# A change to a kernel

A Trainium2 kernel in raw Bass. Each change is traced through the code before it is run; then its result is given, and at the end why.

## The inputs

The reference program's inputs, by name, type and shape:

~~~text
L0_attn_h: float32 [32, 256, 128]
L0_attn_Wl: float32 [128, 128]
L0_attn_Wr: float32 [128, 128]
L0_attn_att_l: float32 [1, 16]
L0_attn_att_r: float32 [1, 16]
L0_attn_Wf: float32 [128, 128]
L0_attn_ln_gamma: float32 [128]
L0_attn_ln_beta: float32 [128]
L0_ffn_w_gate: float32 [352, 128]
L0_ffn_w_up: float32 [352, 128]
L0_ffn_w_down: float32 [128, 352]
L1_attn_Wqkv_w: float32 [384, 128]
L1_attn_Wqkv_b: float32 [384]
L1_attn_out_w: float32 [128, 128]
L1_attn_out_b: float32 [128]
L1_attn_distance_decay: float32 [1]
L1_ffn_wg: float32 [8, 128]
L1_ffn_bg: float32 [8]
L1_ffn_Wgate: float32 [8, 512, 128]
L1_ffn_Wup: float32 [8, 512, 128]
L1_ffn_Wdown: float32 [8, 128, 512]
~~~

## The kernel

This version passes the check below. Parts that the changes do not touch are left out, as marked.

~~~python
import concourse.bass as bass
from concourse import mybir
from contextlib import ExitStack
F32 = mybir.dt.float32
BF16 = mybir.dt.bfloat16
I32 = mybir.dt.int32
U32 = mybir.dt.uint32
ALU = mybir.AluOpType
ACT = mybir.ActivationFunctionType
X = mybir.AxisListType.X
P = 128
LN_EPS = 1e-5
BANK = 512
class Count:
    def __init__(self, sem):
        self.sem, self.base, self.n, self.per, self.rounds, self.it = sem, 0, 0, 0, 0, None
    def mark(self, ins):
        ins.then_inc(self.sem, 1)
        self.n += 1
    def enter(self, it, per, rounds):
        self.base, self.n, self.it, self.per, self.rounds = self.base + self.n, 0, it, per, rounds
    def leave(self):
        assert self.n == self.per, (self.sem, self.n, self.per)
        self.base, self.n, self.it = self.base + self.per * self.rounds, 0, None
    def value(self):
        v = self.base + self.n
        return v if self.it is None else self.it * self.per + v
def build(nc, h, w_lr_t, att, wf_t, ln_gamma, ln_beta, w_gate_up, w_down, w_qkv_t, qk_bias, v_bias,
          w_out_t, out_bias, distance_decay, wg_t, bg, w_gate_t, w_up_t, w_down_t, out, stage=99, dbg=None):
    TOK, D = h.shape
    NT = TOK // P
    NB = NT // 2
    S = 2 * P
    H0, HD0 = 8, 16
    H1, HD1 = 16, 8
    FI = w_down.shape[1]
    BLK = 16
# ... lines 38 to 41 left out
    with ctx:
        def sb(name, shape, dt=F32):
            return ctx.enter_context(nc.sbuf_tensor(name, shape, dt))
        def sem(name):
            return ctx.enter_context(nc.semaphore(name))
        bank = [ctx.enter_context(nc.psum_tensor(f"bank{i}", [P, BANK], F32)) for i in range(8)]
        x = sb("x", [P, NT * D])
        y = sb("y", [P, (NT + 2) * D])
        ident = sb("ident", [P, P])
# ... lines 51 to 58 left out
        def ln_finish(dve, done, var_ready, std_ready, n, mean=mean, rstd=rstd):
            dve.wait_ge(done.sem, done.value())
# ... lines 61 to 63 left out
            dve.wait_ge(done.sem, done.value())
            done.mark(dve.tensor_scalar(mean[:, :], ln_a[:, :], 0.5, None, ALU.mult))
            done.mark(dve.scalar_tensor_tensor(ln_b[:, :], ln_b[:, :], 0.25, ln_b[:, :], ALU.mult, ALU.mult))
            dve.wait_ge(done.sem, done.value())
            dve.scalar_tensor_tensor(ln_a[:, :], rstd[:, :], 1.0 / D, ln_b[:, :], ALU.mult,
                                     ALU.add).then_inc(var_ready, 1)
            dve.wait_ge(std_ready, n)
            done.mark(dve.reciprocal(rstd[:, :], ln_b[:, :]))
            dve.wait_ge(done.sem, done.value())
        def ln_sqrt(act, var_ready, std_ready, n):
            act.wait_ge(var_ready, n)
            act.activation(ln_b[:, :], ln_a[:, :], ACT.Sqrt, bias=eps[:, 0:1]).then_inc(std_ready, 1)
# ... lines 76 to 78 left out
        def sb0(name, shape, dt=F32):
            return l0.enter_context(nc.sbuf_tensor(name, shape, dt))
# ... lines 81 to 88 left out
        DC = -(-FI // P)
# ... lines 90 to 99 left out
        XCH = 4 if NT % 8 == 0 else 1
# ... lines 101 to 109 left out
        def fp4_steps(dve, done, src, amax, scale, inv, t1, t2, dst, nblk, last=None):
            s3, a3, b3, o3 = (v.rearrange("p (n k) -> p n k", k=BLK) for v in (src, t1, t2, dst))
            done.mark(dve.tensor_reduce(amax, s3, X, ALU.max, apply_absolute_value=True))
            dve.wait_ge(done.sem, done.value())
            done.mark(dve.tensor_scalar(scale, amax, 1.0 / 6.0, 1e-12, ALU.mult, ALU.max))
            dve.wait_ge(done.sem, done.value())
            done.mark(dve.reciprocal(inv, scale))
            dve.wait_ge(done.sem, done.value())
            done.mark(dve.tensor_scalar(inv, inv, 1.0 - 2.0 ** -22, None, ALU.mult))
            dve.wait_ge(done.sem, done.value())
            done.mark(dve.tensor_tensor(a3, s3, inv.unsqueeze(2).broadcast_to((P, nblk, BLK)), ALU.mult))
            dve.wait_ge(done.sem, done.value())
            done.mark(dve.tensor_scalar(t2.bitcast(I32), t1.bitcast(I32), 0x7F800000, None, ALU.bitwise_and))
            dve.wait_ge(done.sem, done.value())
            done.mark(dve.tensor_scalar(t2, t2, 1.0, 1.5 * 2.0 ** 22, ALU.max, ALU.mult))
            dve.wait_ge(done.sem, done.value())
            done.mark(dve.tensor_tensor(t1, t1, t2, ALU.add))
            dve.wait_ge(done.sem, done.value())
            done.mark(dve.tensor_tensor(t1, t1, t2, ALU.subtract))
            dve.wait_ge(done.sem, done.value())
            done.mark(dve.tensor_tensor(o3, a3, scale.unsqueeze(2).broadcast_to((P, nblk, BLK)), ALU.mult))
        with nc.Block() as block:
            @block.sync
            def _(sp):
# ... lines 134 to 138 left out
                step = NT // XCH
# ... lines 140 to 144 left out
                sp.dma_start(att_sb[:, :], att.broadcast_to((P, 2 * D))).then_inc(w_loaded, 16)
                sp.dma_start(wf[:, :], wf_t).then_inc(w_loaded, 16)
                sp.dma_start(gamma[:, :], ln_gamma.broadcast_to((P, D))).then_inc(w_loaded, 16)
                sp.dma_start(beta[:, :], ln_beta.broadcast_to((P, D))).then_inc(w_loaded, 16)
                sp.wait_ge(w_loaded, 80)
            @block.gpsimd
            def _(pool):
                pool.memset(w_nat[:, (GUT - 1) * D:GUT * D], 0.0).then_inc(pad_zeroed, 1)
                pool.memset(ident[:, :], 0.0).then_inc(ident_zeroed, 1)
# ... lines 154 to 159 left out
            def _(dve):
# ... lines 161 to 163 left out
                step = NT // XCH
# ... lines 165 to 174 left out
            def _(act):
                act.wait_ge(consts_ready, 3)
                for c in range(3):
                    act.wait_ge(wT_ready, c + 1)
                    if c < 2:
                        act.activation(wgu[:, c * 3 * P:(c + 1) * 3 * P], bank[c][:, 0:3 * P],
                                       ACT.Copy).then_inc(wT_copied, 1)
                    else:
                        act.activation(wdn[:, 0:(DC - 1) * D], bank[2][:, 0:(DC - 1) * D], ACT.Copy)
                        act.activation(wdn[0:DR, (DC - 1) * D:DC * D], bank[2][0:DR, (DC - 1) * D:DC * D],
                                       ACT.Copy).then_inc(wT_copied, 1)
                ln_sqrt(act, var_ready, std_ready, 1)
            @block.tensor
            def _(pe):
# ... lines 189 to 200 left out
        RU = 4 if NB % 4 == 0 else 2
        RDS = NB // RU
        xn = [sb0(f"xn{j}", [P, S]) for j in range(RU)]
# ... lines 204 to 209 left out
        def norm_tiles(dve, t0, dst, src=None, mu=None, rs=None):
            src, mu, rs = src or x, mu or mean, rs or rstd
            for k in range(2):
                ins = dve.tensor_scalar(dst[:, k * D:(k + 1) * D], src[:, bass.ds((t0 + k) * D, D)],
                                        mu[:, bass.ds(t0 + k, 1)], rs[:, bass.ds(t0 + k, 1)],
                                        ALU.subtract, ALU.mult)
            return ins
        with nc.Block() as block:
            @block.vector
            def _(dve):
                dve.sem_inc(scored, 1)
                with dve.Fori(0, RDS) as it:
                    for j in range(RU):
                        norm_tiles(dve, (it * RU + j) * 2, xn[j]).then_inc(xn_ready, 1)
# ... lines 224 to 227 left out
                    for j in range(RU):
                        dve.wait_ge(weighted, it * RU + j + 1)
                        dve.tensor_reduce(s_all[:, bass.ds((it * RU + j) * 4 * H0, 4 * H0)],
                                          ff[j][:, :].rearrange("p (g k) -> p g k", k=HD0), X,
                                          ALU.add).then_inc(scored, 1)
            @block.gpsimd
            def _(pool):
# ... lines 235 to 241 left out
            def _(act):
                act.sem_inc(ff_ready, 1)
                with act.Fori(0, RDS) as it:
                    for j in range(RU):
                        act.wait_ge(xnT_ready, it * RU + j + 1)
                        act.activation(xnT[j][:, :], bank[j][:, 0:S], ACT.Copy).then_inc(xnT_copied, 1)
                    for j in range(RU):
# ... lines 249 to 253 left out
                        act.activation(ff[j][:, :], bank[4 + j][:, :], ACT.Copy).then_inc(ff_ready, 1)
            @block.tensor
            def _(pe):
# ... lines 257 to 270 left out
        CH = min(P, NB * H0)
# ... lines 272 to 291 left out
        with nc.Block() as block:
            @block.tensor
            def _(pe):
# ... lines 295 to 308 left out
            def _(dve):
# ... lines 310 to 312 left out
                for c in range(NCH):
                    ins = dve.tensor_reduce(mx[0:CH, c:c + 1], bank[c][0:CH, 0:S], X, ALU.max)
                smx.mark(ins)
                dve.wait_ge(smx.sem, smx.value())
# ... lines 317 to 321 left out
                dve.wait_ge(smx.sem, smx.value())
                for k in range(2):
                    smx.mark(dve.tensor_tensor(tiles(srm[:, :])[:, :, k, :], s_v[:, :, k, 1, :], by_batch(m_bc[:, :]), ALU.subtract))
                for k in range(2):
                    smx.mark(dve.tensor_tensor(tiles(rowmax[:, :])[:, :, k, :], s_v[:, :, k, 0, :], by_batch(m_bc[:, :]), ALU.add))
                dve.wait_ge(smx.sem, smx.value())
                for k in range(2):
                    smx.mark(dve.tensor_tensor(tiles(a_all[:, :])[:, :, k, :], s_v[:, :, k, 0, :], by_batch(m_bc[:, :]), ALU.add))
                dve.wait_ge(smx.sem, smx.value())
                smx.mark(dve.tensor_tensor(a_all[:, :], a_all[:, :], rowmax[:, :], ALU.subtract))
                dve.wait_ge(z_ready, 1)
                smx.mark(dve.tensor_copy(den[:, :], bank[5][:, 0:HT]))
                dve.wait_ge(smx.sem, smx.value())
                smx.mark(dve.tensor_tensor(by_batch(z_all[:, :]), tiles(den[:, :])[:, :, 0, :], tiles(den[:, :])[:, :, 1, :], ALU.add))
                dve.wait_ge(smx.sem, smx.value())
# ... lines 337 to 339 left out
                dve.wait_ge(smx.sem, smx.value())
                smx.mark(dve.reciprocal(den[:, :], den[:, :]))
                dve.wait_ge(smx.sem, smx.value())
                smx.mark(dve.tensor_tensor(w_all[:, :], a_all[:, :], den[:, :], ALU.mult))
            @block.scalar
            def _(act):
# ... lines 346 to 351 left out
        mean2 = sb0("mean2", [P, NT])
        rstd2 = sb0("rstd2", [P, NT])
# ... lines 354 to 357 left out
        with nc.Block() as block:
            @block.gpsimd
            def _(pool):
                with pool.Fori(0, RDS) as it:
                    pool.wait_ge(ctx_ready, it * RU + 1)
                    for j in range(RU):
                        n = it * RU + j
                        pool.tensor_tensor(ef[j][:, :].rearrange("p (g k) -> p g k", k=HD0),
                                           y[:, bass.ds(n * S, S)].rearrange("p (g k) -> p g k", k=HD0),
                                           e_all[:, bass.ds(n * 2 * H0, 2 * H0)].unsqueeze(2).broadcast_to((P, 2 * H0, HD0)),
                                           ALU.mult).then_inc(ef_ready, 1)
            @block.tensor
            def _(pe):
                pe.sem_inc(ctx_ready, 1)
                with pe.Fori(0, RDS) as it:
# ... lines 373 to 379 left out
                    for j in range(RU):
                        pe.wait_ge(hsa_ready, it * RU + j + 1)
                        for k in range(2):
                            mm = pe.transpose(bank[4 + j][:, k * P:(k + 1) * P], hsa[j][:, k * D:(k + 1) * D], ident[:, :])
# ... lines 384 to 391 left out
            def _(act):
                with act.Fori(0, RDS) as it:
                    for j in range(RU):
                        act.wait_ge(hsaT_ready, it * RU + j + 1)
                        act.activation(ff[j][:, S:2 * S], bank[4 + j][:, 0:S], ACT.Copy).then_inc(hsaT_copied, 1)
                ln_sqrt(act, var_ready, std_ready, 2)
            @block.vector
            def _(dve):
                dve.sem_inc(att_sum, 1)
                with dve.Fori(0, RDS) as it:
                    stat2.enter(it, 2 * RU, RDS)
                    for j in range(RU):
                        norm_tiles(dve, (it * RU + j) * 2, xn[j]).then_inc(xn_again, 1)
                    for j in range(RU):
                        n = it * RU + j
                        dve.wait_ge(ctx_ready, n + 2)
                        for k in range(2):
                            ins = dve.tensor_tensor(hsa[j][:, k * D:(k + 1) * D].rearrange("p (h c) -> p h c", h=H0),
                                                    bank[j][:, 0:D].rearrange("p (h c) -> p h c", h=H0),
                                                    w_all[:, bass.ds((n * 2 + k) * H0, H0)].unsqueeze(2)
                                                    .broadcast_to((P, H0, HD0)), ALU.mult)
                        ins.then_inc(hsa_ready, 1)
                    for j in range(RU):
                        n = it * RU + j
                        dve.wait_ge(fh_ready, n + 1)
                        dve.wait_ge(xn_again, n + 1)
                        dve.tensor_tensor(y[:, bass.ds(n * S, S)], bank[4 + j][:, S:2 * S], xn[j][:, :],
                                          ALU.add).then_inc(att_sum, 1)
                    for j in range(RU):
                        n = it * RU + j
                        dve.wait_ge(att_sum, n + 2)
                        for k in range(2):
                            stat2.mark(dve.bn_stats(stats[:, bass.ds((n * 2 + k) * 6, 6)],
                                                    y[:, bass.ds((n * 2 + k) * D, D)]))
                stat2.leave()
                ln_finish(dve, stat2, var_ready, std_ready, 2, mean2, rstd2)
        if stage == 1:
            dsem = sem("dsem")
            with nc.Block() as block:
                @block.sync
                def _(sp):
                    sp.dma_start(out.rearrange("(t p) d -> p t d", p=P), y[:, 0:NT * D].rearrange("p (t d) -> p t d", d=D)).then_inc(dsem, 16)
                    sp.wait_ge(dsem, 16)
            l0.close()
            return
# ... lines 437 to 465 stand in the diff
                lambda: dve.reciprocal(inv, scale),
                lambda: dve.tensor_scalar(inv, inv, 1.0 - 2.0 ** -22, None, ALU.mult),
                lambda: dve.tensor_tensor(a3, s3, inv.unsqueeze(2).broadcast_to((P, nblk, BLK)), ALU.mult),
                lambda: dve.tensor_scalar(t2.bitcast(I32), t1.bitcast(I32), 0x7F800000, None, ALU.bitwise_and),
# ... lines 470 to 607 stand in the diff
                @block.sync
                def _(sp):
                    sp.dma_start(out.rearrange("(t p) d -> p t d", p=P), x[:, :].rearrange("p (t d) -> p t d", d=D)).then_inc(dsem, 16)
                    sp.wait_ge(dsem, 16)
            l0.close()
            return
        l0.close()
        RG = TOK + P
        TILES = (2 * TOK + NE * (P - 1)) // P
        TAIL = -(-(TILES - 4 * NB) // 4)
        TT = 4 * (NB + TAIL)
        DUMMY = NE * RG
        x_rows = nc.dram_tensor("moe_x_rows", [DUMMY + P, D], F32).ap()
        y_rows = nc.dram_tensor("moe_y_rows", [TT * P, D], F32).ap()
        parts_dram = nc.dram_tensor("qk_parts", [2, D, 3, 2, S], BF16).ap()
        wgm = sb("wgm", [P, NE * HID])
        wum = sb("wum", [P, NE * HID])
        wdm = sb("wdm", [P, NE * HID])
        wqkv = sb("wqkv", [P, 3 * D])
        wo = sb("wo", [P, D])
        qkb = sb("qkb", [P, 2])
        vb = sb("vb", [P, D])
        ob = sb("ob", [P, D])
        wgt = sb("wgt", [P, NE])
        bgb = sb("bgb", [P, NE])
        dd = sb("dd", [P, 1])
        decay = sb("decay", [P, 2 * S])
        w1 = sb("w1", [P, NT])
        w2 = sb("w2", [P, NT])
        slot1 = sb("slot1", [P, NT], U32)
        slot2 = sb("slot2", [P, NT], U32)
        table = sb("table", [P, 2 * TT], I32)
        back1 = sb("back1", [P, NT], U32)
        back2 = sb("back2", [P, NT], U32)
        w1_loaded = [sem(f"l1_loaded{i}") for i in range(2)]
        rt = ExitStack()
        def sbr(name, shape, dt=F32):
            return rt.enter_context(nc.sbuf_tensor(name, shape, dt))
        xnR = [sbr(f"xnR{j}", [P, S]) for j in range(RU)]
        xnR_in = [sbr(f"xnR_in{j}", [P, S]) for j in range(RU)]
        tri = sbr("tri", [P, P])
        zero_tile = sbr("zero_tile", [P, D])
        NL = NT * NE
# ... lines 651 to 659 left out
        m1, m2, mu_ = sbr("m1", [P, NT]), sbr("m2", [P, NT]), sbr("mu_", [P, NT])
# ... lines 661 to 668 left out
        et, first, trow, tcol = (sbr(f"tt{i}", [P, TT]) for i in range(4))
        slotf = sbr("slotf", [P, NT])
# ... lines 671 to 678 left out
        with nc.Block() as block:
            @block.sync
            def _(sp):
                for dst, src in ((wqkv[:, :], w_qkv_t), (wo[:, :], w_out_t), (qkb[:, :], qk_bias),
                                 (vb[:, :], v_bias.broadcast_to((P, D))), (ob[:, :], out_bias.broadcast_to((P, D))),
                                 (wgt[:, :], wg_t), (bgb[:, :], bg.broadcast_to((P, NE))),
                                 (dd[:, :], distance_decay.broadcast_to((P, 1)))):
                    sp.dma_start(dst, src).then_inc(w1_loaded[0], 16)
                for dst, src in ((wgm, w_gate_t), (wum, w_up_t), (wdm, w_down_t)):
                    flat = src.rearrange("p e n -> p (e n)") if len(src.shape) == 3 else src.rearrange("p e c n -> p (e c n)")
                    sp.dma_start(dst[:, :], flat).then_inc(w1_loaded[1], 16)
# ... lines 690 to 694 left out
            def _(pool):
# ... lines 696 to 701 left out
                pool.memset(y[:, NT * D:(NT + 2) * D], 0.0).then_inc(iotas, 1)
# ... lines 703 to 707 left out
                for t in range(NT):
                    for s in (slot1, slot2):
                        pool.indirect_dma_start(x_rows[:, :], bass.IndirectOffsetOnAxis(ap=s[:, t:t + 1], axis=0),
                                                y[:, t * D:(t + 1) * D], None).then_inc(scattered, 16)
                for e in range(NE):
                    pool.indirect_dma_start(x_rows[:, :], bass.IndirectOffsetOnAxis(ap=padrow_i[:, e:e + 1], axis=0),
                                            zero_tile[:, :], None).then_inc(pads_done, 16)
                pool.wait_ge(scattered, 32 * NT)
                pool.wait_ge(pads_done, 16 * NE)
            @block.scalar
            def _(act):
                with act.Fori(0, RDS) as it:
                    for j in range(RU):
                        act.wait_ge(rxT_ready, it * RU + j + 1)
                        act.activation(xnR[j][:, :], bank[j][:, 0:S], ACT.Copy).then_inc(rxT_copied, 1)
                act.wait_ge(rt_c.sem, DIST_AT)
                act.activation(decay[:, :], dist[:, :], ACT.Exp, scale=-1.0).then_inc(dec_exp, 1)
# ... lines 725 to 727 left out
            def _(pe):
# ... lines 729 to 749 left out
            def _(dve):
# ... lines 751 to 756 left out
                dve.sem_inc(lg_done, 1)
                with dve.Fori(0, RDS) as it:
                    for j in range(RU):
                        n = it * RU + j
                        norm_tiles(dve, n * 2, xnR_in[j])
                        norm_tiles(dve, n * 2, y[:, bass.ds(n * S, S)]).then_inc(rx_ready, 1)
                    for j in range(RU):
                        n = it * RU + j
                        dve.wait_ge(lg_ready, n + 1)
                        dve.tensor_tensor(by_e(lg[:, bass.ds(n * 2 * NE, 2 * NE)]), by_e(bank[4 + j][:, 0:2 * NE]),
                                          over_t(bgb[:, :], 2), ALU.add).then_inc(lg_done, 1)
                c = rt_c
                def then(*ins):
                    for i in ins:
                        c.mark(i)
                    dve.wait_ge(c.sem, c.value())
# ... lines 773 to 782 left out
                dve.wait_ge(lg_done, NB + 1)
# ... lines 784 to 806 left out
                src, dst, s = cumA, cumB, 1
                while s < NT:
# ... lines 809 to 811 left out
                    src, dst, s = dst, src, 2 * s
# ... lines 813 to 827 left out
                dve.sem_inc(route_done, 1)
                then(dve.tensor_copy(tl[:, :], cnt_i[:, :]))
                src, dst, s = tl, ctA, 1
                while s < NE:
                    then(dve.tensor_copy(dst[:, 0:s], src[:, 0:s]),
                         dve.tensor_tensor(dst[:, s:NE], src[:, s:NE], src[:, 0:NE - s], ALU.add))
                    src, dst, s = dst, (ctB if dst is ctA else ctA), 2 * s
# ... lines 835 to 854 left out
        if stage == 25:
            dsem = sem("dsem")
            dbg2 = sb("dbg2", [P, D])
            with nc.Block() as block:
                @block.vector
                def _(dve):
# ... lines 861 to 864 left out
                def _(sp):
# ... lines 866 to 922 left out
        with nc.Block() as block:
            @block.sync
            def _(sp):
                def load_rows(i, t):
                    row = sp.value_load(table[0:1, bass.ds(t, 1)], min_val=0, max_val=DUMMY)
                    sp.dma_start(xr[i][:, :], x_rows[bass.ds(row, P), :]).then_inc(x_in[i], 16)
                def store_rows(i, t):
                    sp.dma_start(y_rows[bass.ds(t * P, P), :], yr[i][:, :]).then_inc(y_out, 16)
                def stack(k, j):
                    sp.wait_ge(parts_done, k + 1)
                    sp.sem_inc(sp_passed, 1)
                    sp.dma_start(parts_dram[j].rearrange("p a s n -> p (a s n)"), qkp[:, :]).then_inc(parts_out, 16)
                    sp.wait_ge(parts_out, (k + 1) * 16)
                    sp.sem_inc(sp_passed, 1)
# ... lines 937 to 941 left out
                sp.sem_inc(y_out, 16)
# ... lines 943 to 946 left out
                with sp.Fori(0, NITM) as it:
                    for j in range(2):
                        n = it * 2 + j
                        sp.wait_ge(scores, n * UNITS + 1)
                        sp.sem_inc(sp_passed, 1)
                        stack(n + 1, 1 - j)
                        for i in range(4):
                            sp.wait_ge(misc_full, n * NM + 3 + MISC_OPS.index(f"xT{i}") + 1)
                            sp.sem_inc(sp_passed, 1)
                            load_rows(i, n * 4 + 4 + i)
                            sp.wait_ge(misc_free, n * NM + 3 + MISC_OPS.index(f"y{i}") + 1)
                            sp.sem_inc(sp_passed, 1)
# ... lines 959 to 968 left out
                sp.wait_ge(stacked, (NB + 1) * 16 * 2 * len(PAIRS))
            @block.tensor
            def _(pe):
                def full(ins):
                    ins.then_inc(misc_full, 1)
# ... lines 974 to 1005 left out
                pe.sem_inc(scores, 1)
                pe.sem_inc(turned, EARLY)
                pe.sem_inc(pv, 2)
# ... lines 1009 to 1091 left out
            def _(act):
                def evacuate(op, i, m):
                    dst = {"nT": (nT[:, :], misc[:, 0:S]), "xT": (xrT[:, :], misc[:, 0:P]), "hT": (hT[:, :], misc[:, :]),
                           "aT": (atT[:, :], misc[:, 0:S])}[op]
                    act.wait_ge(misc_full, m + 1)
                    act.activation(dst[0], dst[1], ACT.Copy).then_inc(misc_free, 1)
                def split(k):
# ... lines 1099 to 1101 left out
                    act.activation(qkp[:, 0:2 * S], qk[:, :], ACT.Copy).then_inc(part1, 1)
                    act.wait_ge(rest1, k + 1)
                    act.activation(qkp[:, 2 * S:4 * S], qk[:, :], ACT.Copy).then_inc(part2, 1)
                def tanh(t):
                    act.wait_ge(gu_full, t + 1)
                    act.activation(hh[:, :], G_BANK[:, :], ACT.Tanh, scale=0.5).then_inc(tanh_done, 1)
                act.sem_inc(exped, EARLY)
                act.sem_inc(ot_done, 2)
                evacuate("nT", 0, 0)
                split(0)
                with act.Fori(0, NITM) as it:
                    for j in range(2):
                        n = it * 2 + j
                        for s in range(SLOTS):
# ... lines 1116 to 1121 left out
                            if 2 <= s < UNITS + 2:
# ... lines 1123 to 1125 left out
                                act.activation(pt[u % (2 * HG)][:, :], T_BANK[u % 2][:, :], ACT.Exp, scale=-1.0).then_inc(exped, 1)
                            if s == 3:
                                split(n + 1)
                            if s >= 7 and (s - 7) % HG == 0 and (s - 7) // HG < NHG:
# ... lines 1130 to 1132 left out
                                act.activation(ot[g % 2][:, :], O_BANK[:, (g % 2) * S:(g % 2 + 1) * S], ACT.Copy).then_inc(ot_done, 1)
# ... lines 1134 to 1143 left out
            def _(dve):
                def qk_out(k, m):
# ... lines 1146 to 1148 left out
                    dve.tensor_tensor(qk[:, :].rearrange("p (s n) -> p s n", s=2), misc[:, :].rearrange("p (s n) -> p s n", s=2),
                                      qkb[:, :].unsqueeze(2).broadcast_to((P, 2, S)), ALU.add).then_inc(misc_free, 1)
                    dve.wait_ge(misc_free, m + 1)
                    dve.sem_inc(qk_ready, 1)
                def v_out(j, m):
                    dve.wait_ge(misc_full, m + 1)
                    for c in range(2):
                        ins = dve.tensor_tensor(va3(j)[:, c, :, 0:HD1], misc[:, c * D:(c + 1) * D].rearrange("p (h w) -> p h w", w=HD1),
                                                vb[:, :].rearrange("p (h w) -> p h w", w=HD1), ALU.add)
                    ins.then_inc(misc_free, 1)
                def norm_next(n):
                    dve.tensor_copy(nin[:, :], y[:, bass.ds(n * S, S)]).then_inc(n_copied, 1)
                def hidden(t):
                    dve.wait_ge(tanh_done, t + 1)
                    dve.scalar_tensor_tensor(hh[:, :], hh[:, :], 1.0, G_BANK[:, :], ALU.add, ALU.mult).then_inc(h_half, 1)
                    dve.wait_ge(h_half, t + 1)
                    dve.scalar_tensor_tensor(hh[:, :], hh[:, :], 0.5, U_BANK[:, :], ALU.mult, ALU.mult).then_inc(h_done, 1)
# ... lines 1166 to 1169 left out
                dve.sem_inc(scored_max, EARLY)
                dve.sem_inc(h_done, 1)
# ... lines 1172 to 1179 left out
                with dve.Fori(0, NITM) as it:
                    for j in range(2):
# ... lines 1182 to 1184 left out
                        for s in range(SLOTS):
                            if s < UNITS:
                                dve.wait_ge(scores, n * UNITS + s + 2)
                                dve.wait_ge(turned, n * UNITS + s - 3 + EARLY)
                                dve.sem_inc(dve_passed, 1)
                                for i in range(QT):
                                    q = (s % 4) * QT + i
                                    ins = dve.tensor_tensor_reduce(sc[s % 4][:, i * S:(i + 1) * S], S_BANK[s % 2][:, i * S:(i + 1) * S],
                                                                   decay[:, i * S:(i + 1) * S], 1.0, -3.0e38,
                                                                   ALU.mult, ALU.max, rmx[:, q:q + 1])
                                ins.then_inc(scored_max, 1)
# ... lines 1196 to 1198 left out
                            for op in SLOT_OPS.get(s, []):
# ... lines 1200 to 1216 left out
                                elif op == "pr":
                                    dve.wait_ge(misc_full, m + 1)
                                    dve.wait_ge(ob_added, n + 1)
                                    dve.tensor_tensor(x[:, bass.ds(n * S, S)], x[:, bass.ds(n * S, S)], misc[:, 0:S],
                                                      ALU.add).then_inc(misc_free, 1)
# ... lines 1222 to 1229 left out
            def _(pool):
                def rest(k):
                    pool.wait_ge(part1, k + 1)
                    pool.tensor_tensor(qk[:, :], qk[:, :], qkp[:, 0:2 * S], ALU.subtract).then_inc(rest1, 1)
                    pool.wait_ge(part2, k + 1)
                    pool.tensor_tensor(qkp[:, 4 * S:6 * S], qk[:, :], qkp[:, 2 * S:4 * S], ALU.subtract).then_inc(parts_done, 1)
                pool.sem_inc(subbed, EARLY)
# ... lines 1237 to 1239 left out
                with pool.Fori(0, NITM) as it:
                    for j in range(2):
                        n = it * 2 + j
                        v = x[:, bass.ds(n * S, S)].rearrange("p (k d) -> p k d", d=D)
                        pool.tensor_tensor(v, v, ob[:, :].unsqueeze(1).broadcast_to((P, 2, D)), ALU.add).then_inc(ob_added, 1)
                        for s in range(UNITS):
                            pool.wait_ge(scored_max, n * UNITS + s + 1 + EARLY)
                            pool.sem_inc(pool_passed, 1)
                            for i in range(QT):
                                q = (s % 4) * QT + i
                                ins = pool.tensor_scalar(sc[s % 4][:, i * S:(i + 1) * S], sc[s % 4][:, i * S:(i + 1) * S],
# ... lines 1251 to 1261 left out
        with nc.Block() as block:
            @block.gpsimd
            def _(pool):
# ... lines 1265 to 1271 left out
            def _(dve):
# ... lines 1273 to 1279 left out
            def _(sp):
# ... lines 1281 to 1317 left out
def kernel(**inputs):
# ... lines 1319 to 1325 left out
    for name in _INS:
        a = _np.ascontiguousarray(laid[name])
        arrays[f"in_{name}_dram"] = a
        args.append(nc.dram_tensor(f"in_{name}_dram", a.shape, _mybir.dt.from_np(a.dtype), kind="ExternalInput").ap())
# ... lines 1330 to 1334 left out
~~~

## The check

Each version is built for the chip and then run in the instruction-level simulator with its race detector on. The run must end, and the outputs must be finite and agree with the reference within bounds. A version can fail by a data race, a semaphore race, a deadlock, NaN or inf, wrong values, a read of memory that it has not written, or a refusal by the build. The simulator fills memory that was never written with NaN and refuses most reads of bytes that still belong to an earlier tile. The race detector takes semaphore waits and drains, with what follows from them, as order. Queue order serves between TensorE's matmuls and transposes, except in the row-tile case below; on another engine it does not order a compute instruction's write after an earlier compute instruction's read, whatever the distance. It also counts as data races, when nothing orders them, two engines on one PSUM bank and 32-partition quadrant, reads included; two matmuls from different row tiles of one tiling mode into one bank and quadrant; and two Pool instructions in which different Q7 cores both read or both write the same 16 partitions, the cores being counted from each operand's start partition. A wait on an engine's compute instruction covers its earlier compute instructions. Most reads of SBUF or PSUM bytes last written under another tensor's name are refused, padding included.

## Change 1, to the kernel above

~~~diff
--- before.py
+++ after.py
@@ -437,29 +437,33 @@
         HB = 2 * FI
         FU = 2
         FRD = NB // FU
-        qa, qs, qi, q1, q2, xqT, sg, hq, hqT, ly = ([] for _ in range(10))
+        assert FRD > 2
+        qa, qs, qi, q1, q2, xa, xs, xi, x1, x2, xqT, sg, hq, hqT, ly = ([] for _ in range(15))
         for j in range(FU):
-            qa.append(sb0(f"q_amax{j}", [P, HB // BLK]))
-            qs.append(sb0(f"q_scale{j}", [P, HB // BLK]))
-            qi.append(sb0(f"q_inv{j}", [P, HB // BLK]))
-            q1.append(sb0(f"q_t1{j}", [P, HB]))
-            q2.append(sb0(f"q_t2{j}", [P, HB]))
+            for amax, scale, inv, t1, t2, cols, of in ((xa, xs, xi, x1, x2, S, "x"), (qa, qs, qi, q1, q2, HB, "h")):
+                amax.append(sb0(f"q{of}_amax{j}", [P, cols // BLK]))
+                scale.append(sb0(f"q{of}_scale{j}", [P, cols // BLK]))
+                inv.append(sb0(f"q{of}_inv{j}", [P, cols // BLK]))
+                t1.append(sb0(f"q{of}_t1{j}", [P, cols]))
+                t2.append(sb0(f"q{of}_t2{j}", [P, cols]))
             xqT.append(sb0(f"xqT{j}", [P, S]))
+            sg.append(sb0(f"sg{j}", [P, HB]))
             hq.append(sb0(f"hq{j}", [P, HB]))
             hqT.append(sb0(f"hqT{j}", [P, 2 * DC * P]))
             ly.append(sb0(f"ly{j}", [P, S]))
+        mr2 = sb0("mr2", [P, NT])
         fx_added, fh_added = sem("f_x_added"), sem("f_h_added")
         fx_quant, fh_quant, fx_sub, fh_sub = sem("f_x_quant"), sem("f_h_quant"), sem("f_x_sub"), sem("f_h_sub")
         xqT_ready, xqT_copied, gu_ready, silu_ready = sem("f_xqT_ready"), sem("f_xqT_copied"), sem("f_gu_ready"), sem("f_silu")
         hqT_ready, hqT_copied, ffn_ready = sem("f_hqT_ready"), sem("f_hqT_copied"), sem("f_ffn_ready")
-        ly_ready, ly_scaled, ly_done = sem("f_ly_ready"), sem("f_ly_scaled"), sem("f_ly_done")
+        mr2_ready, ly_ready, ly_scaled, ly_done = sem("f_mr2"), sem("f_ly_ready"), sem("f_ly_scaled"), sem("f_ly_done")
+        ly_added, hidden_ready, ffn_added = sem("f_ly_added"), sem("f_hidden"), sem("f_ffn_added")
         ffn = Count(sem("f_dve"))
-        FSTEPS = FU * (1 + 8 + 1 + 8 + 2 + 2)
-        def fp4_part(dve, done, j, src, cols):
+        FA, FB, FC = FU * (1 + 1 + 8), FU * (1 + 8), FU * 2
+        def fp4_part(dve, src, cols, amax, scale, inv, t1, t2):
             nblk = cols // BLK
-            s3, a3 = (v.rearrange("p (n k) -> p n k", k=BLK) for v in (src, q1[j][:, 0:cols]))
-            t1, t2 = q1[j][:, 0:cols], q2[j][:, 0:cols]
-            amax, scale, inv = qa[j][:, 0:nblk], qs[j][:, 0:nblk], qi[j][:, 0:nblk]
+            s3, a3 = (v.rearrange("p (n k) -> p n k", k=BLK) for v in (src, t1[:, :]))
+            t1, t2, amax, scale, inv = (v[:, :] for v in (t1, t2, amax, scale, inv))
             return [
                 lambda: dve.tensor_reduce(amax, s3, X, ALU.max, apply_absolute_value=True),
                 lambda: dve.tensor_scalar(scale, amax, 1.0 / 6.0, 1e-12, ALU.mult, ALU.max),
@@ -470,138 +474,185 @@
                 lambda: dve.tensor_scalar(t2, t2, 1.0, 1.5 * 2.0 ** 22, ALU.max, ALU.mult),
                 lambda: dve.tensor_tensor(t1, t1, t2, ALU.add),
             ]
-        def fp4_finish(pool, j, n, dst, cols, added, sub, quant):
+        def fp4_finish(pool, n, dst, cols, t1, t2, scale, added, sub, quant):
             nblk = cols // BLK
             pool.wait_ge(added, n + 1)
-            pool.tensor_tensor(q1[j][:, 0:cols], q1[j][:, 0:cols], q2[j][:, 0:cols], ALU.subtract).then_inc(sub, 1)
+            pool.tensor_tensor(t1[:, :], t1[:, :], t2[:, :], ALU.subtract).then_inc(sub, 1)
             pool.wait_ge(sub, n + 1)
             pool.tensor_tensor(dst.rearrange("p (n k) -> p n k", k=BLK),
-                               q1[j][:, 0:cols].rearrange("p (n k) -> p n k", k=BLK),
-                               qs[j][:, 0:nblk].unsqueeze(2).broadcast_to((P, nblk, BLK)), ALU.mult).then_inc(quant, 1)
+                               t1[:, :].rearrange("p (n k) -> p n k", k=BLK),
+                               scale[:, :].unsqueeze(2).broadcast_to((P, nblk, BLK)), ALU.mult).then_inc(quant, 1)
         with nc.Block() as block:
             @block.vector
             def _(dve):
-                ffn.mark(dve.nop())
-                with dve.Fori(0, FRD) as it:
-                    ffn.enter(it, FSTEPS, FRD)
-                    for j in range(FU):
-                        n = it * FU + j
-                        dve.wait_ge(xqT_copied, it * FU + 1)
-                        ffn.mark(norm_tiles(dve, n * 2, xn[j]))
+                def interleave(steps):
+                    for step in zip(*steps):
+                        dve.wait_ge(ffn.sem, ffn.value())
+                        for f in step:
+                            ffn.mark(f())
                     dve.wait_ge(ffn.sem, ffn.value())
-                    for step in zip(*[fp4_part(dve, ffn, j, xn[j][:, :], S) for j in range(FU)]):
-                        dve.wait_ge(ffn.sem, ffn.value())
+                def stage_a(r, first=False):
+                    if not first:
+                        dve.wait_ge(xqT_copied, r * FU)
                         for j in range(FU):
-                            ffn.mark(step[j]())
-                    dve.wait_ge(ffn.sem, ffn.value())
+                            n = r * FU - FU + j
+                            dve.wait_ge(ly_done, n + 1)
+                            ffn.mark(dve.tensor_tensor(x[:, bass.ds(n * S, S)], x[:, bass.ds(n * S, S)], ly[j][:, :], ALU.add))
+                    for j in range(FU):
+                        ffn.mark(norm_tiles(dve, (r * FU + j) * 2, xn[j]))
+                    interleave([fp4_part(dve, xn[j][:, :], S, xa[j], xs[j], xi[j], x1[j], x2[j]) for j in range(FU)])
                     dve.sem_inc(fx_added, FU)
-                    for j in range(FU):
-                        n = it * FU + j
-                        dve.wait_ge(ly_done, it * FU + 1)
-                        ffn.mark(norm_tiles(dve, n * 2, ly[j], y, mean2, rstd2))
-                    dve.wait_ge(ffn.sem, ffn.value())
-                    dve.sem_inc(ly_ready, FU)
-                    for j in range(FU):
-                        n = it * FU + j
-                        dve.wait_ge(silu_ready, n + 1)
-                        for k in range(2):
-                            ins = dve.tensor_tensor(hq[j][:, k * FI:(k + 1) * FI], hq[j][:, k * FI:(k + 1) * FI],
+                    if not first:
+                        dve.sem_inc(ly_added, FU)
+                def stage_b(r):
+                    for j in range(FU):
+                        dve.wait_ge(silu_ready, r * FU + j + 1)
+                        for k in range(2):
+                            ins = dve.tensor_tensor(hq[j][:, k * FI:(k + 1) * FI], sg[j][:, k * FI:(k + 1) * FI],
                                                     bank[4 * j + 2 * k + 1][:, 0:FI], ALU.mult)
                         ffn.mark(ins)
-                    dve.wait_ge(fx_quant, (it + 1) * FU)
-                    for step in zip(*[fp4_part(dve, ffn, j, hq[j][:, :], HB) for j in range(FU)]):
-                        dve.wait_ge(ffn.sem, ffn.value())
-                        for j in range(FU):
-                            ffn.mark(step[j]())
                     dve.wait_ge(ffn.sem, ffn.value())
+                    dve.sem_inc(hidden_ready, FU)
+                    interleave([fp4_part(dve, hq[j][:, :], HB, qa[j], qs[j], qi[j], q1[j], q2[j]) for j in range(FU)])
                     dve.sem_inc(fh_added, FU)
-                    for j in range(FU):
-                        n = it * FU + j
-                        dve.wait_ge(ly_done, n + 2)
-                        ffn.mark(dve.tensor_tensor(x[:, bass.ds(n * S, S)], x[:, bass.ds(n * S, S)], ly[j][:, :], ALU.add))
-                    for j in range(FU):
-                        n = it * FU + j
+                def stage_c(r):
+                    for j in range(FU):
+                        n = r * FU + j
                         dve.wait_ge(ffn_ready, n + 1)
-                        dve.wait_ge(ffn.sem, ffn.value())
-                        ffn.mark(dve.tensor_tensor(x[:, bass.ds(n * S, S)], x[:, bass.ds(n * S, S)],
-                                                   bank[4 * j][:, 0:S], ALU.add))
-                        dve.wait_ge(ffn.sem, ffn.value())
+                        v = x[:, bass.ds(n * S, S)].rearrange("p (k d) -> p k d", d=D)
+                        for k in range(2):
+                            ins = dve.tensor_tensor(v[:, k, :], v[:, k, :], bank[4 * j + 2 * k][:, DC * P:DC * P + D], ALU.add)
+                        ffn.mark(ins)
+                    dve.wait_ge(ffn.sem, ffn.value())
+                    dve.sem_inc(ffn_added, FU)
+                    for j in range(FU):
+                        n = r * FU + j
                         for k in range(2):
                             ins = dve.bn_stats(stats[:, bass.ds((n * 2 + k) * 6, 6)], x[:, bass.ds((n * 2 + k) * D, D)])
                         ffn.mark(ins)
+                dve.scalar_tensor_tensor(mr2[:, :], mean2[:, :], -1.0, rstd2[:, :], ALU.mult, ALU.mult).then_inc(mr2_ready, 1)
+                stage_a(0, first=True)
+                stage_a(1)
+                stage_b(0)
+                with dve.Fori(0, FRD - 2) as it:
+                    ffn.enter(it, FA + FB + FC, FRD - 2)
+                    stage_a(it + 2)
+                    stage_c(it)
+                    stage_b(it + 1)
                 ffn.leave()
+                for j in range(FU):
+                    n = NB - FU + j
+                    dve.wait_ge(ly_done, n + 1)
+                    ffn.mark(dve.tensor_tensor(x[:, n * S:(n + 1) * S], x[:, n * S:(n + 1) * S], ly[j][:, :], ALU.add))
+                stage_c(FRD - 2)
+                stage_b(FRD - 1)
+                stage_c(FRD - 1)
                 ln_finish(dve, ffn, var_ready, std_ready, 3)
             @block.gpsimd
             def _(pool):
-                pool.sem_inc(ly_done, 1)
-                with pool.Fori(0, FRD) as it:
-                    for j in range(FU):
-                        n = it * FU + j
-                        fp4_finish(pool, j, n, xn[j][:, :], S, fx_added, fx_sub, fx_quant)
-                    for j in range(FU):
-                        n = it * FU + j
+                def tokens(r):
+                    for j in range(FU):
+                        fp4_finish(pool, r * FU + j, xn[j][:, :], S, x1[j], x2[j], xs[j], fx_added, fx_sub, fx_quant)
+                    for j in range(FU):
+                        n = r * FU + j
                         pool.wait_ge(ly_ready, n + 1)
                         v = ly[j][:, :].rearrange("p (k d) -> p k d", d=D)
                         pool.tensor_tensor(v, v, gamma[:, :].unsqueeze(1).broadcast_to((P, 2, D)), ALU.mult).then_inc(ly_scaled, 1)
                         pool.wait_ge(ly_scaled, n + 1)
                         pool.tensor_tensor(v, v, beta[:, :].unsqueeze(1).broadcast_to((P, 2, D)), ALU.add).then_inc(ly_done, 1)
-                    for j in range(FU):
-                        n = it * FU + j
-                        fp4_finish(pool, j, n, hq[j][:, :], HB, fh_added, fh_sub, fh_quant)
+                def hidden(r):
+                    for j in range(FU):
+                        fp4_finish(pool, r * FU + j, hq[j][:, :], HB, q1[j], q2[j], qs[j], fh_added, fh_sub, fh_quant)
+                tokens(0)
+                with pool.Fori(0, FRD - 1) as it:
+                    tokens(it + 1)
+                    hidden(it)
+                hidden(FRD - 1)
             @block.scalar
             def _(act):
-                act.sem_inc(xqT_copied, 1)
-                with act.Fori(0, FRD) as it:
-                    for j in range(FU):
-                        act.wait_ge(xqT_ready, it * FU + j + 1)
-                        act.activation(xqT[j][:, :], bank[4 * j][:, 0:S], ACT.Copy).then_inc(xqT_copied, 1)
-                    for j in range(FU):
-                        act.wait_ge(gu_ready, it * FU + j + 1)
-                        for k in range(2):
-                            ins = act.activation(hq[j][:, k * FI:(k + 1) * FI], bank[4 * j + 2 * k][:, 0:FI], ACT.Silu)
+                def tokens(r, first=False):
+                    if not first:
+                        act.wait_ge(ly_added, r * FU)
+                    for j in range(FU):
+                        for k in range(2):
+                            t = (r * FU + j) * 2 + k
+                            ins = act.activation(ly[j][:, k * D:(k + 1) * D], y[:, bass.ds(t * D, D)], ACT.Identity,
+                                                 bias=mr2[:, bass.ds(t, 1)], scale=rstd2[:, bass.ds(t, 1)])
+                        ins.then_inc(ly_ready, 1)
+                    for j in range(FU):
+                        act.wait_ge(xqT_ready, r * FU + j + 1)
+                        for k in range(2):
+                            ins = act.activation(xqT[j][:, k * P:(k + 1) * P], bank[4 * j + 2 * k][:, 0:P], ACT.Copy)
+                        ins.then_inc(xqT_copied, 1)
+                    for j in range(FU):
+                        act.wait_ge(gu_ready, r * FU + j + 1)
+                        for k in range(2):
+                            ins = act.activation(sg[j][:, k * FI:(k + 1) * FI], bank[4 * j + 2 * k][:, 0:FI], ACT.Silu)
                         ins.then_inc(silu_ready, 1)
-                    for j in range(FU):
-                        act.wait_ge(hqT_ready, it * FU + j + 1)
-                        for k in range(2):
-                            b = bank[4 * j + 2 * k + 1]
+                def hidden(r):
+                    for j in range(FU):
+                        act.wait_ge(hqT_ready, r * FU + j + 1)
+                        for k in range(2):
+                            b = bank[4 * j + 2 * k]
                             o = k * DC * P
                             act.activation(hqT[j][:, o:o + (DC - 1) * P], b[:, 0:(DC - 1) * P], ACT.Copy)
                             ins = act.activation(hqT[j][0:DR, o + (DC - 1) * P:o + DC * P], b[0:DR, (DC - 1) * P:DC * P], ACT.Copy)
                         ins.then_inc(hqT_copied, 1)
+                act.wait_ge(mr2_ready, 1)
+                tokens(0, first=True)
+                with act.Fori(0, FRD - 1) as it:
+                    tokens(it + 1)
+                    hidden(it)
+                hidden(FRD - 1)
                 ln_sqrt(act, var_ready, std_ready, 3)
             @block.tensor
             def _(pe):
-                with pe.Fori(0, FRD) as it:
-                    pe.wait_ge(ffn.sem, it * FSTEPS + 1)
-                    for j in range(FU):
-                        pe.wait_ge(fx_quant, it * FU + j + 1)
-                        for k in range(2):
-                            mm = pe.transpose(bank[4 * j][:, k * P:(k + 1) * P], xn[j][:, k * D:(k + 1) * D], ident[:, :])
+                def tokens(r, first=False, second=False):
+                    if not first:
+                        pe.wait_ge(silu_ready, r * FU)
+                    if not first and not second:
+                        pe.wait_ge(ffn_added, (r - 1) * FU)
+                    for j in range(FU):
+                        pe.wait_ge(fx_quant, r * FU + j + 1)
+                        for k in range(2):
+                            mm = pe.transpose(bank[4 * j + 2 * k][:, 0:P], xn[j][:, k * D:(k + 1) * D], ident[:, :])
                         mm.then_inc(xqT_ready, 1)
-                    for j in range(FU):
-                        pe.wait_ge(xqT_copied, it * FU + j + 2)
+                    if not first:
+                        pe.wait_ge(hidden_ready, r * FU)
+                    for j in range(FU):
+                        pe.wait_ge(xqT_copied, r * FU + j + 1)
                         for k in range(2):
                             for g in range(2):
                                 mm = pe.matmul(bank[4 * j + 2 * k + g][:, 0:FI], xqT[j][:, k * P:(k + 1) * P],
                                                wgu[:, g * FI:(g + 1) * FI], start=True, stop=True)
                         mm.then_inc(gu_ready, 1)
-                    for j in range(FU):
-                        pe.wait_ge(fh_quant, it * FU + j + 1)
+                def hidden(r, last=False):
+                    if not last:
+                        pe.wait_ge(silu_ready, (r + 2) * FU)
+                    for j in range(FU):
+                        pe.wait_ge(fh_quant, r * FU + j + 1)
                         for k in range(2):
                             for c in range(DC):
                                 m = P if c < DC - 1 else DR
-                                mm = pe.transpose(bank[4 * j + 2 * k + 1][0:m, c * P:(c + 1) * P],
+                                mm = pe.transpose(bank[4 * j + 2 * k][0:m, c * P:(c + 1) * P],
                                                   hq[j][:, k * FI + c * P:k * FI + c * P + m], ident[:, :])
                         mm.then_inc(hqT_ready, 1)
                     for j in range(FU):
-                        pe.wait_ge(hqT_copied, it * FU + j + 1)
+                        pe.wait_ge(hqT_copied, r * FU + j + 1)
                         for k in range(2):
                             for c in range(DC):
                                 m = P if c < DC - 1 else DR
                                 o = (k * DC + c) * P
-                                mm = pe.matmul(bank[4 * j][:, k * D:(k + 1) * D], hqT[j][0:m, o:o + P],
+                                mm = pe.matmul(bank[4 * j + 2 * k][:, DC * P:DC * P + D], hqT[j][0:m, o:o + P],
                                                wdn[0:m, c * D:(c + 1) * D], start=(c == 0), stop=(c == DC - 1))
                         mm.then_inc(ffn_ready, 1)
+                tokens(0, first=True)
+                tokens(1, second=True)
+                hidden(0)
+                with pe.Fori(0, FRD - 2) as it:
+                    tokens(it + 2)
+                    hidden(it + 1)
+                hidden(FRD - 1, last=True)
         if stage == 2:
             dsem = sem("dsem")
             with nc.Block() as block:
~~~

### Trace

1. The diff, in order.
   - Allocation: scratch is split into an x set (xa, xs, xi, x1, x2, S columns) and an h set (qa to q2, HB columns), per j. New names are sg[j] and mr2, with semaphores f_mr2, f_ly_added, f_hidden and f_ffn_added. FSTEPS becomes FA, FB, FC.
   - `fp4_part` and `fp4_finish` take their buffers as arguments.
   - DVE: stages a, b and c are skewed by rounds. The nop mark goes.
   - Pool: tokens(r) and hidden(r), skewed. The `ly_done` seed goes.
   - ACT: ly is normalised here by Identity with bias and scale pointers. Silu goes to sg. hqT is read from the even banks. The `xqT_copied` seed goes.
   - PE: x transposes go to bank 4j+2k columns 0:P, gate to 4j+2k and up to 4j+2k+1. Hidden transposes go to 4j+2k, and down to 4j+2k columns DC*P:DC*P+D.

2. Do the shapes fit a bank? The preparation copies `wgu[:, c * 3 * P:(c + 1) * 3 * P]` for c in 0, 1, so 2*FI is at most 768, FI at most 384 and DC at most 3. D is H0*HD0 = 128. Down ends at column 3*128+128 = 512 at most, which is BANK. Hidden transposes stay below DC*P, so down does not overwrite them. `start=(c == 0)` clears the bank's bits, but each (j, k) has its own even bank and only one accumulation is open there. Closed.

3. Does the Python bind correctly? In `t1, t2, amax, scale, inv = (v[:, :] for v in (t1, ...))` the tuple is evaluated before assignment, and a3 was formed from the full x1 or q1. S/16 and HB/16 match the allocated widths. The tensor names differ by "x" and "h".

4. Do the counts agree? `fp4_part` has 8 lambdas. Stage a marks 2 adds + 2 norms + 16 = 20 = FA. Stage b marks 2 + 16 = 18 = FB. Stage c marks 2 + 2 = 4 = FC. One trip gives 42, so the assert in `leave` holds. Before the loop: 18 (a(0) without adds), 20, 18, so base is 56. In trip 0 the first interleave wait is for 56 + 4 = 60, which is reachable. After FRD-2 trips the base is 56 + 42*(FRD-2). No other engine waits on ffn.sem now; PE's old wait on it went with the nop.

5. Does the start-up run? DVE a(0) needs nothing and posts fx_added 2. Pool finishes x, fx_quant 2. PE tokens(0) transposes, ACT copies (xqT_copied 2), gate and up run, and ACT posts silu_ready 2. ACT first waits for `mr2_ready`, posted by DVE's first instruction; ly_ready 2 follows, then pool's ly_done 2.
   DVE a(1) waits xqT_copied 2 and ly_done 1, 2, and posts fx_added 4 and ly_added 2. ACT tokens(1) waits ly_added 2 and is met. DVE b(0) waits silu_ready 1, 2 and posts hidden_ready 2 and fh_added 2. PE tokens(1) waits silu_ready 2, fx_quant 3, 4 and hidden_ready 2, all reached. ACT then brings silu_ready to 4.
   PE hidden(0) waits silu_ready 4 and fh_quant 1. Pool reaches hidden(0) after tokens(1), whose ly_ready 3, 4 come from ACT tokens(1).

6. A middle trip, it = 0. DVE a(2) waits xqT_copied 4 and ly_done 3, 4: met by tokens(1). DVE c(0) waits ffn_ready 1, 2 from hidden(0), whose ACT copies sit after ACT tokens(1). It posts ffn_added 2. PE tokens(2) waits silu_ready 4, ffn_added 2 and fx_quant 5, 6, then hidden_ready 4 from b(1). DVE b(1) needs silu_ready 3, 4, already posted. ACT tokens(2) needs ly_added 4 from a(2). No cycle appears.

7. The last trips. The PE loop ends with tokens(FRD-1), hidden(FRD-2). The latter waits silu_ready (FRD-2+2)*2 = 2*FRD, posted by ACT tokens(FRD-1), which precedes ACT hidden(FRD-2). Pool and ACT loops of FRD-1 trips end with the same pair. DVE then adds the last ly (ly_done up to NB), runs c(FRD-2), b(FRD-1), c(FRD-1). The assert ensures a nonempty loop. No wait asks for more than is posted.

8. PSUM, even banks: can PE write while another engine reads?
   - tokens(r) transposes over c(r-2)'s down result: guarded by ffn_added (r-1)*FU, posted after DVE waits for its adds. Silu of r-1: guarded by silu_ready r*FU.
   - Gate matmul over xT: guarded by xqT_copied r*FU+j+1, posted on the k = 1 copy.
   - hidden(r) transposes over gate(r+1): guarded by silu_ready (r+2)*FU.
   - Down over ACT's hqT reads: guarded by hqT_copied r*FU+j+1. While ACT reads j = 1 banks 4 and 6, down for j = 0 writes 0 and 2.
   
   The unguarded place is `hidden(FRD - 1, last=True)`, as c(FRD-2) may still read the even banks. It waits fh_quant (FRD-1)*2+1, which needs fh_added from b(FRD-1), placed after c(FRD-2) waited for its adds. That wait closes it, and silu of that round precedes b as well.

9. PSUM, odd banks. Only up matmuls write them and only stage b reads them. Matmuls of r wait hidden_ready r*FU, posted after the products completed. ACT and DVE never share a bank: Silu reads the even banks and b the odd ones. Stage c reads even banks after ffn_ready of its j, when ACT's reads for that j have finished; ACT returns to them only after xqT_ready, itself behind ffn_added. The Trainium skill makes reads against reads a collision on one bank and quadrant, so this mattered; it holds.

10. SBUF reuse.
   - xn, x1, x2, xs: a(r) rewrites after xqT_copied r*FU, which implies transposes and fx_quant for r-1.
   - hq, q1, q2, qs: b(r) follows c(r-1), whose ffn_ready implies hidden(r-1) transposes and pool's work.
   - sg: Silu(r) waits gu_ready(r), behind hidden_ready r*FU.
   - ly: ACT waits ly_added r*FU; a(r) posts it after its adds completed.
   - xqT: ACT already waited gu_ready for r-1. hqT: hqT_ready for r comes from a PE instruction after the down matmuls of r-1.
   - Does a same-engine write follow an unguarded read on DVE? The ly add to x rows of r-1 follows the norm read of those rows, waited in the previous interleave. The adds in c(r) follow the ly add of a(r+1), waited there; at the tail, c(FRD-2)'s wait covers the final ly adds before c(FRD-1). The bn_stats read follows a wait, and those rows are not written again in the block.

11. Values. mr2 = (mean2 * -1) * rstd2, and Identity computes rstd2*y + mr2, the old normalisation up to rounding; gamma and beta follow on pool. The Trainium skill gives ACTIVATE scale and bias as [128,1] pointer operands, so both are legal. mean2 and rstd2 come from the previous block's `ln_finish`, whose last lines wait for completion. x still receives ly and then ffn, and its norm is taken before either.

12. New memory before first read: sg is written over both FI halves, xqT over both P halves, and hqT rows 0:DR only where `hqT[j][0:m, ...]` reads. mr2 is written whole. Stage b and c instructions have one PSUM input each, and pool touches no PSUM. Growth is about 10 KiB per partition in the l0 scope; the left-out allocations are not printed, so no total can be formed. The semaphore count grows by four, and the total is not printed either.

13. Weighing. The riskiest access is the final hidden transpose into even banks without its own wait, closed by the chain fh_quant, fh_added, b(FRD-1) after c(FRD-2). Counts, bank guards and value paths hold at first, middle and last trips. What remains is space and builder limits in unprinted parts. The forecast is that the version passes.

Verdict before the run: it passes the check (chance of passing: 88 in 100).

### Result

The version passed the check.

## Why change 1 passed

A near version failed with a data race:

~~~text
PsumBankConflict: PSUM bank conflict (core 0): PE WRITE(bank0) and the earlier Activation READ(bank0) both use PSUM bank 0, partitions 0-31, and nothing orders them: the earlier instruction is Activation instruction #145 and engine PE is only synchronized with Activation instructions through #144.
Prior Instruction I-1788 : ACT Activation wait:S[f_gu_ready]>=1 out=[dt.float32@sg0_set:[[704, 128], [1, 352]]] in=[dt.float32@bank0_set:[[512, 128], [1, 352]], 0, 1, 0] func=ActivationFunctionType.Silu 
[cut]
~~~

From that version to this one:

~~~diff
--- before.py
+++ after.py
@@ -458,5 +458,5 @@
         hqT_ready, hqT_copied, ffn_ready = sem("f_hqT_ready"), sem("f_hqT_copied"), sem("f_ffn_ready")
         mr2_ready, ly_ready, ly_scaled, ly_done = sem("f_mr2"), sem("f_ly_ready"), sem("f_ly_scaled"), sem("f_ly_done")
-        ly_added, hidden_ready = sem("f_ly_added"), sem("f_hidden")
+        ly_added, hidden_ready, ffn_added = sem("f_ly_added"), sem("f_hidden"), sem("f_ffn_added")
         ffn = Count(sem("f_dve"))
         FA, FB, FC = FU * (1 + 1 + 8), FU * (1 + 8), FU * 2
@@ -525,4 +525,5 @@
                         ffn.mark(ins)
                     dve.wait_ge(ffn.sem, ffn.value())
+                    dve.sem_inc(ffn_added, FU)
                     for j in range(FU):
                         n = r * FU + j
@@ -607,5 +608,9 @@
             @block.tensor
             def _(pe):
-                def tokens(r, first=False):
+                def tokens(r, first=False, second=False):
+                    if not first:
+                        pe.wait_ge(silu_ready, r * FU)
+                    if not first and not second:
+                        pe.wait_ge(ffn_added, (r - 1) * FU)
                     for j in range(FU):
                         pe.wait_ge(fx_quant, r * FU + j + 1)
@@ -643,7 +648,9 @@
                         mm.then_inc(ffn_ready, 1)
                 tokens(0, first=True)
-                with pe.Fori(0, FRD - 1) as it:
-                    tokens(it + 1)
-                    hidden(it)
+                tokens(1, second=True)
+                hidden(0)
+                with pe.Fori(0, FRD - 2) as it:
+                    tokens(it + 2)
+                    hidden(it + 1)
                 hidden(FRD - 1, last=True)
         if stage == 2:
~~~

The most fragile place is PE `tokens(r)`, which transposes into `bank[4 * j + 2 * k]`, the even banks that the previous round's Silu reads. `pe.wait_ge(silu_ready, r * FU)` keeps it right. The rule is in the check and on the PSUM skill page: two engines on one bank and quadrant need an order.

The near version lacked that line. Its earlier access is Activation #145, waiting `S[f_gu_ready]>=1`, reading 352 columns of bank0 and writing `sg0`: round 0's first Silu, j = 0, k = 0. The message does not name the PE instruction. It is likely the first transpose of `tokens(1)`. Without the new waits, that transpose hangs on `fx_quant` 3, which comes from DVE `stage_a(1)`. That stage waits `xqT_copied` 2, the last token copy on ACT, likely #144, and nothing about Silu. This matches "only synchronized with Activation instructions through #144". `hidden_ready`, which implies Silu, is waited only after the transposes, so it protects the gate and up matmuls alone.

The same hunk adds `pe.wait_ge(ffn_added, (r - 1) * FU)`, which orders the transposes after DVE's reads of the down result in `stage_c(r - 2)`. No shown run tests that wait by itself. The final `hidden` is covered by `fh_quant`, which descends from `stage_b(FRD - 1)`, placed after `stage_c(FRD - 2)`.

The trace in hindsight. The forecast was right. Step 8 decided it: it names `silu_ready r*FU` as the guard over Silu, the order whose absence the near run shows.

Step 9 is false in "ACT and DVE never share a bank": both read the even banks, at different times, in Silu and the copies and in `stage_c`. Also false there is "ACT returns to them only after xqT_ready". After `stage_c(FRD - 2)`, ACT returns in `hidden(FRD - 1)` through `hqT_ready`, ordered by `fh_quant` and `stage_b(FRD - 1)`.

The recounted marks 20, 18, 4, 42 and base 56 hold. The pass settles step 12's open space and semaphore totals, which rested on left-out allocations. Chip behaviour was not run.

To carry over. When a software-pipelining change lets the next round's transposes reuse PSUM banks, trace the first write's own waits back to every last reader of the bank on each engine, and repeat this for the peeled last round. A wait placed only before the later matmuls does not cover the transposes.
